# A change to a kernel

A Trainium2 kernel in raw Bass. Each change is traced through the code before it is run; then its result is given, and at the end why.

## The inputs

From the reference program:

~~~python
kernel_name = 'mk_xattn_seq_d4_seqx_r8_5ddc14'
~~~

The reference program's inputs, by name, type and shape:

~~~text
x: float32 [4, 256, 256]
ctx_2048: float32 [4, 256, 256]
mask_BxS2_bf1: bool [4, 256]
mask_BxS2_ik0: int32 [4, 256]
mask_Bx1xSxS2_ff0: float32 [4, 1, 256, 256]
L0_xattn_ln1_scale: float32 [256]
L0_xattn_ln1_offset: float32 [256]
L0_xattn_wq1: float32 [256, 2048]
L0_xattn_bq1: float32 [2048]
L0_xattn_wk1: float32 [256, 2048]
L0_xattn_bk1: float32 [2048]
L0_xattn_wv1: float32 [256, 2048]
L0_xattn_bv1: float32 [2048]
L0_xattn_wo1: float32 [2048, 256]
L0_xattn_bo1: float32 [256]
L0_xattn_bias_k1: float32 [1, 1, 16, 128]
L0_xattn_bias_v1: float32 [1, 1, 16, 128]
L0_xattn_ln2_scale: float32 [256]
L0_xattn_ln2_offset: float32 [256]
L0_xattn_wq2: float32 [256, 2048]
L0_xattn_bq2: float32 [2048]
L0_xattn_wk2: float32 [256, 2048]
L0_xattn_bk2: float32 [2048]
L0_xattn_wv2: float32 [256, 2048]
L0_xattn_bv2: float32 [2048]
L0_xattn_wo2: float32 [2048, 256]
L0_xattn_bo2: float32 [256]
L0_xattn_bias_k2: float32 [1, 1, 16, 128]
L0_xattn_bias_v2: float32 [1, 1, 16, 128]
L0_xattn_ln_mlp_scale: float32 [256]
L0_xattn_ln_mlp_offset: float32 [256]
L0_xattn_w_fc1: float32 [256, 1024]
L0_xattn_b_fc1: float32 [1024]
L0_xattn_w_fc2: float32 [1024, 256]
L0_xattn_b_fc2: float32 [256]
L1_xattn_ln1_w: float32 [256]
L1_xattn_ln1_b: float32 [256]
L1_xattn_q_w: float32 [256, 256]
L1_xattn_q_b: float32 [256]
L1_xattn_k_w: float32 [256, 256]
L1_xattn_k_b: float32 [256]
L1_xattn_v_w: float32 [256, 256]
L1_xattn_v_b: float32 [256]
L1_xattn_cproj_w: float32 [256, 256]
L1_xattn_cproj_b: float32 [256]
L1_xattn_ln2_w: float32 [256]
L1_xattn_ln2_b: float32 [256]
L1_xattn_fc_w: float32 [256, 1024]
L1_xattn_fc_b: float32 [1024]
L1_xattn_proj_w: float32 [1024, 256]
L1_xattn_proj_b: float32 [256]
L2_xattn_q_w: float32 [256, 256]
L2_xattn_q_b: float32 [256]
L2_xattn_kv_w: float32 [256, 512]
L2_xattn_kv_b: float32 [512]
L2_xattn_out_w: float32 [256, 256]
L2_xattn_out_b: float32 [256]
L2_xattn_postnorm_w: float32 [256]
L2_xattn_mlp_w1: float32 [256, 1024]
L2_xattn_mlp_b1: float32 [1024]
L2_xattn_mlp_w2: float32 [1024, 256]
L2_xattn_mlp_b2: float32 [256]
L3_xattn_Wq: float32 [256, 256]
L3_xattn_bq: float32 [256]
L3_xattn_Wk: float32 [256, 64]
L3_xattn_bk: float32 [64]
L3_xattn_Wv: float32 [256, 64]
L3_xattn_bv: float32 [64]
L3_xattn_Wo: float32 [256, 256]
L3_xattn_bo: float32 [256]
L3_xattn_gamma: float32 [256]
L3_xattn_beta: float32 [256]
~~~

## The kernel

This version passes the check below. Parts that the changes do not touch are left out, as marked.

~~~python
import math
from contextlib import ExitStack
import concourse.bass as bass
from concourse import mybir
F32 = mybir.dt.float32
F32R = mybir.dt.float32r
BF16 = mybir.dt.bfloat16
ALU = mybir.AluOpType
ACT = mybir.ActivationFunctionType
AX = mybir.AxisListType
NB = 4
TOK = 256
CH = 2048
NI = 128
SC = 1.0 / float(128.0 ** 0.5)
# ... lines 16 to 23 left out
class Waits:
    def __init__(self, engine):
        self.engine, self.made = engine, {}
    def wait_ge(self, sem, value):
        if value > self.made.get(sem.name, 0):
            self.engine.wait_ge(sem, value)
            self.made[sem.name] = value
def f32(ap):
    return ap.bitcast(F32)
COLS = {}
def _cols():
    at = 0
# ... lines 36 to 55 left out
NROW = len(ROWS)
QSCALE = {18: 0.25, 21: 1.0 / 16.0, 24: 8.0 ** -0.5}
# ... lines 58 to 83 left out
def mm3(pe, o, wh, wl, xh, xl, first, last, skip=False):
    pe.matmul(o, wh, xh, start=first, stop=False, skip_group_check=skip)
    pe.matmul(o, wh, xl, start=False, stop=False, skip_group_check=skip)
    return pe.matmul(o, wl, xh, start=False, stop=last, skip_group_check=skip)
def ln_stats(dve, w, S, tag, k, src, scr, rms=False):
# ... lines 89 to 99 left out
def ln_rsqrt(pool, w, S, tag, k, scr, eps, neghalf, rms=False):
# ... lines 101 to 109 left out
def ln_norm(dve, w, S, tag, k, src, scr, rms=False):
# ... lines 111 to 162 left out
class Common:
    def __init__(self, nc, top, dram):
        self.nc, self.dram = nc, dram
        self.S = Sems(nc, top)
# ... lines 167 to 185 left out
    def col(self, name, i, j=0, n=1):
        at = COLS[name, i][0] + j
        return self.cols[:, at:at + n]
def piece_sp(c, k):
    S, r, p = c.S, k % 4, PIECES[k]
# ... lines 191 to 197 left out
def piece_parts(c, k):
# ... lines 199 to 203 left out
    _, chunk, slot, j = p
    scale = (SC if chunk < 16 else QSCALE.get(chunk, 1.0)) if j == 0 else 1.0
    w = c.W[slot]
    return src, w[:, 512 * j:512 * j + 512], w[:, CH + 512 * j:CH + 512 * j + 512], scale
def piece_act(c, k):
    S, w = c.S, c.act_w
    src, hi, lo, scale = piece_parts(c, k)
# ... lines 211 to 218 left out
    if scale != 1.0:
        c.act.activation(hi, src, ACT.Identity, scale=scale).then_inc(S["act_split"])
    else:
        c.act.copy(hi, src).then_inc(S["act_split"])
def piece_dve(c, k):
    S, w = c.S, c.dve_w
    src, hi, lo, scale = piece_parts(c, k)
# ... lines 226 to 231 left out
def piece_pool(c, k):
    S, w = c.S, c.pool_w
    src, hi, lo, scale = piece_parts(c, k)
# ... lines 235 to 246 left out
        self.hTh, self.hTl = sb("mhTh", [128, 2, 512], F32R), sb("mhTl", [128, 2, 512], F32R)
# ... lines 248 to 263 left out
    S, w = c.S, c.pe_w
# ... lines 265 to 274 left out
def mlp_ahead_dve(c, s, b, x):
    S, dve, w, m, scr = c.S, c.dve, c.dve_w, s.m, s.scr(c, b)
    src = s.src[:, 2 * b:2 * b + 2, :]
    if x == "stats":
        w.wait_ge(S[s.n_src[0]], s.n_src[1] + b)
        ln_stats(dve, w, S, "ln", s.ln + b, src, scr, s.rms)
    elif x == "norm":
        ln_norm(dve, w, S, "ln", s.ln + b, src, scr, s.rms)
    elif x == "scale":
        w.wait_ge(S["m_hT"], 4 * m + b + 1)
        for d in range(2):
            ps = s.M[b][:, d * 256:d * 256 + 256]
            if s.rms:
                z = dve.tensor_scalar(scr["xn"][:, d, :], ps, c.col("m_s", m, d), None, ALU.mult)
            else:
                z = dve.tensor_scalar(scr["xn"][:, d, :], ps, c.col("m_s", m, d), c.col("m_o", m, d), ALU.mult,
                                      ALU.add)
        z.then_inc(S["m_hf"])
    elif x == "parts":
# ... lines 294 to 296 left out
def mlp_sp(c, s, prev, nxt):
    sp, w, S = c.sp, c.sp_w, c.S
    before_end(c, w, prev)
    sp.dma_start(s.b2[:], c.dram["rows"][s.row]).then_inc(S["ld_b2"], 16)
    if s.m:
        spread_done(c, w, s.m)
    for i in sorted(s.pieces):
# ... lines 304 to 311 stand in the diff
    def fc1(i):
        g, f = i // 8, i % 8
        W = c.W[s.wa]
# ... lines 315 to 329 left out
    def fc2(i):
        g, f = i // 8, i % 8
        W = c.W[s.wb]
        w.wait_ge(S["m_gl"], 16 * m + i + 1)
        split_done(S, w, chunk_done(cb, f // 2))
        if f == 0:
# ... lines 336 to 341 left out
            else:
                w.wait_ge(S["t_ex"], prev.o["ex"] + prev.all("ex"))
                if g == 1:
                    w.wait_ge(S["t_os"], prev.o["os"] + prev.all("os"))
                    w.wait_ge(S["h_y"], 4 * prev.l)
# ... lines 347 to 352 left out
    for i in range(17):
# ... lines 354 to 360 left out
        for b, x in NORMS.get(i, ()):
            if x == "turn":
                if b == 2 and m == 0:
                    w.wait_ge(S["dve_ot"], NI)
# ... lines 365 to 372 stand in the diff
        f, I = i % 8, 16 * m + i
        w.wait_ge(S["m_f1"], I + 1)
        w.wait_ge(S["m_gl"], I - 1)
        act.activation(s.G[:, i % 2, :], s.F[i % 2][:], s.gelu, bias=c.col("m_b1", m, f)).then_inc(S["m_gelu"])
    before_end(c, w, prev)
    for i in range(17):
        if i < 16:
            gelu(i)
        for k in s.pieces.get(i, ()):
            piece_act(c, k)
        if m:
            for x in prev.post_at(i):
                heads_post_act(c, prev, 3, x)
# ... lines 386 to 393 stand in the diff
        I = 16 * m + i
        w.wait_ge(S["m_gelu"], I + 1)
# ... lines 396 to 400 left out
    def residual(i):
        g = i // 8
        for b in (2 * g, 2 * g + 1):
# ... lines 404 to 406 left out
            dve.tensor_tensor(Xb, s.A2[g][b % 2][:].rearrange("p (a b) -> p a b", a=2), Xb, ALU.add
                              ).then_inc(S["m_x"])
    before_end(c, w, prev)
    for i in range(17):
        if i < 16:
            gelu_parts(i)
        for k in s.pieces.get(i, ()):
# ... lines 414 to 416 left out
        if m:
            for x in prev.post_at(i):
# ... lines 419 to 426 stand in the diff
        w.wait_ge(S["ln_xn"], s.ln + b + 1)
        w.wait_ge(S["ld_b2"], 16 * (m + 1))
# ... lines 429 to 432 left out
    for i in range(17):
        for b, x in NORMS.get(i, ()):
            if x == "stats":
# ... lines 436 to 439 left out
        if i == 2:
            out_bias(2)
# ... lines 442 to 449 stand in the diff
    else:
        w.wait_ge(c.S["t_pv"], prev.o["pv"] + prev.all("pv"))
        w.wait_ge(c.S["t_os"], prev.o["os"] + prev.all("os"))
def mlp_end(c, w, m):
    S = c.S
    w.wait_ge(S["m_f2"], 16 * m + 16)
    w.wait_ge(S["m_gelu"], 16 * m + 16)
    w.wait_ge(S["m_x"], 4 * m + 4)
    w.wait_ge(S["m_xb"], 4 * m + 4)
    if m:
        w.wait_ge(S["h_y"], 4 * m)
# ... lines 461 to 465 left out
AHEAD = {114: [(0, "stats")], 115: [(0, "norm")], 116: [(0, "turn"), (0, "scale")], 118: [(0, "parts")],
         119: [(1, "stats")], 120: [(1, "norm")], 121: [(1, "turn"), (1, "scale")], 128: [(1, "parts")]}
# ... lines 468 to 477 left out
        self.nm, self.ls, self.rl = (sb(n, [128, 4, 2]) for n in ("nm", "ls", "rl"))
# ... lines 479 to 486 left out
def attn_sp(c, s):
    S, sp, w, dram = c.S, c.sp, c.sp_w, c.dram
# ... lines 489 to 507 left out
    sp.dma_start(s.bo[:], dram["rows"][ROWS["bo0"]]).then_inc(S["ld_bo"], 16)
    for t in range(NI + 4):
# ... lines 510 to 517 left out
        if t == 48:
            w.wait_ge(S["pool_xb"], 4)
            sp.dma_start(s.bo[:], dram["rows"][ROWS["bo1"]]).then_inc(S["ld_bo"], 16)
def attn_pe(c, s, nxt):
    S, pe, w = c.S, c.pe, c.pe_w
    def warm(n, bank):
        for _ in range(n):
# ... lines 525 to 530 left out
    def queries_keys(i):
# ... lines 532 to 538 left out
        for d in range(2):
            at = d * 256 + o
# ... lines 541 to 544 left out
        for d in range(2):
            at = 512 + d * 256 + o
# ... lines 547 to 549 left out
    def values(i):
        a, b, h = dec(i)
        p, t = h // 2, i % 2
        W = c.W[p]
# ... lines 554 to 556 left out
        for d in range(2):
            t0, at = b * 256 + t * 128, 1024 + d * 256
# ... lines 559 to 589 left out
    def project(i):
        a, b, h = dec(i)
        n, p = i // 16, h // 2
        W, o = c.W[p], 1536 + (h % 2) * 256
        w.wait_ge(S["dve_ot"], i + 1)
        split_done(S, w, chunk_done(8 * a + p, 3))
        if h == 0:
            w.wait_ge(S["dve_x"], n)
        for t in range(2):
            m = mm3(pe, s.accB[:, t * 256:t * 256 + 256], s.OTh[:, t * 128:t * 128 + 128],
                    s.OTl[:, t * 128:t * 128 + 128], W[:, o:o + 256], W[:, CH + o:CH + o + 256],
                    h == 0 and t == 0, h == 15, skip=True)
        m.then_inc(S["pe_w"])
# ... lines 603 to 630 left out
def attn_act(c, s, nxt):
    S, act, w = c.S, c.act, c.act_w
    def tokens_high(n):
        w.wait_ge(S["dve_hf"], n + 1)
        w.wait_ge(S["pe_qk"], 16 * (n - 1))
        act.copy(c.hTh[:, :, (n % 2) * 256:(n % 2) * 256 + 256], s.scr["xn"][:]).then_inc(S["act_hhi"])
# ... lines 637 to 662 left out
    def heads_out(i):
# ... lines 664 to 666 left out
        act.activation(s.OTh[:], s.OTB[:, 0:256], ACT.Identity, bias=c.col("bias_v", a, h)).then_inc(S["act_ot"])
# ... lines 668 to 696 left out
def attn_dve(c, s, nxt):
    S, dve, w = c.S, c.dve, c.dve_w
# ... lines 699 to 701 left out
    def stats(n):
# ... lines 703 to 707 left out
    def norm(n):
# ... lines 709 to 718 left out
    def tokens_low(n):
        w.wait_ge(S["act_hhi"], n + 1)
        x = slice((n % 2) * 256, (n % 2) * 256 + 256)
        dve.tensor_tensor(c.hTl[:, :, x], xn[:], f32(c.hTh[:, :, x]), ALU.subtract).then_inc(S["dve_hlo"])
# ... lines 723 to 738 left out
    def values_less(m):
        vb = s.VB[:].rearrange("p (a b) -> p a b", a=2)
# ... lines 741 to 748 left out
    def sums(i):
# ... lines 750 to 752 left out
        dve.reciprocal(s.rl[:, r, :], s.ls[:, r, :]).then_inc(S["dve_rl"])
# ... lines 754 to 767 left out
    def key_biases(a):
# ... lines 769 to 773 left out
        dve.tensor_copy(s.BK[:, :, 0, 0], c.col("bias_k", a, 0, 16)).then_inc(S["dve_bk1"])
# ... lines 775 to 781 left out
    for a in range(2):
        dve.tensor_scalar(s.bqs[:, a, :], c.col("bq", a, 0, 16), SC, None, ALU.mult).then_inc(S["dve_bqs"])
# ... lines 784 to 830 left out
def attn_pool(c, s, nxt):
    S, pool, w = c.S, c.pool, c.pool_w
# ... lines 833 to 860 left out
    for t in range(NI + 4):
# ... lines 862 to 876 left out
        for b, x in AHEAD.get(t, ()):
            if x == "stats":
                mlp_rsqrt(c, nxt, b)
def attn_end(c, w):
    S = c.S
# ... lines 882 to 892 left out
MEET = {1: (2, 2), 2: (2, 4), 3: (1, 1)}
KEPT = {1: 8, 2: 7, 3: 6}
TILE_COUNTS = {"s": (64, 128, 128), "mx": (64, 128, 256), "st": (64, 128, 128), "ex": (64, 128, 128),
               "pv": (16, 16, 32), "os": (16, 16, 32), "g": (16, 32, 32)}
IN_MLP = {1: {0: ["mask"], 4: ["maskrow"], 6: ["k0", "k1", "kh", "kl"], 7: ["v0", "v1", "va", "k_out", "mask_out"],
              8: ["stats"], 9: ["norm"], 10: ["turn", "scale"], 11: ["th", "tl"], 12: ["q0", "q1", "qh", "ql"],
              13: ["q_out", "stats+"], 14: ["norm+"]},
          2: {0: ["mask"], 4: ["maskrow"], 6: ["k0", "k1", "kh", "kl"], 7: ["v0", "v1", "va", "k_out", "mask_out"],
              9: ["turn", "th", "tl"], 10: ["q0", "q1", "qh", "ql"], 11: ["q_out", "x0", "x1", "xh", "xl"],
# ... lines 902 to 925 stand in the diff
    def __init__(self, c, l, sl, n_x, Y):
        self.l, self.W, self.n_x, self.Y = l, c.W[sl], n_x, Y
# ... lines 928 to 931 left out
        self.G, self.L = GROUP[l], LAG[l]
        self.NR, self.NV = RING[l]
        self.P, self.KP = nh // 2, nkv if l == 3 else nkv // 2
        self.N = NB * self.P
        self.WD = WIDTH[l]
        self.TB = 2 * self.P * self.units // self.WD
        self.T = NB * self.TB
# ... lines 939 to 943 left out
        self.o = {n: sum(k[:l - 1]) for n, k in TILE_COUNTS.items()}
        self.SB, self.STB, self.OB, self.MB, self.RB, self.PB = c.B[1:3], c.B[3:5], c.B[0], c.B[5], c.B[6], c.B[7]
        self.n_po = 2 * (nh // 16)
        self.qh, self.ql, self.kh, self.kl = (c.stage[:, n, :].bitcast(F32R).rearrange("p (a b) -> p a b", a=2)
# ... lines 948 to 956 left out
    def take_first(self, c):
# ... lines 958 to 963 left out
        else:
            self.mask = c.dram[f"mask{self.l}"]
            self.mraw = sb("mraw", [128, 2, 256], self.mask.dtype)
            self.mrow = sb("mrow", [128, 2, self.NK], F32R)
        if self.l == 2:
            self.xh, self.xl = sb("xh", [128, 2, 256], F32R), sb("xl", [128, 2, 256], F32R)
        self.vb, self.ob = sb("vb", [128, 256]), sb("ob", [128, 256])
        self.qbs = sb("qbs", [128, 2])
    def take_rest(self, c):
# ... lines 973 to 976 left out
        self.PT = [sb("PT", [128, self.nkt, 256]) for _ in range(self.NPT)]
        self.nm = sb("nm", [128, 4, self.G, 2])
        self.np = sb("np", [128, 2, 2, 2, self.G // 2, 2], F32R)
        self.rows = sb("rows", [128, 2, 128], F32R)
# ... lines 981 to 987 left out
        self.rl = sb("rl", [128, 2, self.nh])
        self.OTh, self.OTl = sb("OTh", [128, 2, 256], F32R), sb("OTl", [128, 2, 256], F32R)
# ... lines 990 to 1009 stand in the diff
        return self.T + self.L + sum(MEET[self.l])
    def unit(self, n):
        return n // 2 // self.units, n // 2 % self.units, n % 2
    def in_step(self, n):
        return range(self.WD * n, self.WD * n + self.WD) if 0 <= n < self.T else ()
    def pk(self, b):
        return 4 * (self.l - 1) + b
# ... lines 1017 to 1022 left out
    def turns_at(self, n):
        g, r = divmod(n - TURN[self.l] + 1, self.G * self.units // self.WD)
        return [g - 1] if r == 0 and 0 < g <= 2 * self.N // self.G else []
    def attends_at(self, n):
        off, parts = MEET[self.l]
        g, k = divmod(n - self.L - off + 1, self.four)
        m = self.nkt // parts
        return [(g - 1, m * k + e) for e in range(m)] if 0 < g <= self.N // 2 and k < parts else []
# ... lines 1031 to 1033 left out
    S = c.S
# ... lines 1035 to 1049 left out
def ones_queries(c, s, j):
    if s.l != 3 and j < s.NR:
        c.act.copy(s.Q[j][:], c.units[:].unsqueeze(1).broadcast_to([128, s.P, 256]))
def ones_values(c, s, j):
    n = s.nkt * s.nkv * 32 // 256
    c.act.copy(s.V[j][:].rearrange("p a b c -> p (a b c)").rearrange("p (a b) -> p a b", b=256),
               c.units[:].unsqueeze(1).broadcast_to([128, n, 256])).then_inc(c.S["ones_qv"])
# ... lines 1057 to 1063 stand in the diff
    else:
        w.wait_ge(S["m_hf"], 4 * (l - 1) + 4)
        return
    if before == "t" and l == 1:
        w.wait_ge(S["h_hf"], b + 1)
    elif before == "t":
        w.wait_ge(S["h_lo"], k + 1)
    elif before == "v":
        w.wait_ge(S["v0"], k + 1)
    elif before == "w":
        w.wait_ge(S["v1"], b + 1)
    elif before == "x":
        w.wait_ge(S["lx"], b + 1)
    else:
        w.wait_ge(S["l" + before], k + 1)
def heads_prep_sp(c, s, b, x):
    S, sp, w, dram, l = c.S, c.sp, c.sp_w, c.dram, s.l
# ... lines 1081 to 1086 left out
    def spread(P, rows, dst, n, sem):
        for y in range(2):
            at = slice(64 * y + n, 64 * y + n + 3 * d - 2, 3)
            src = P[64 * y:64 * y + 64] if rows == 128 else P[0:64, 0, :]
            sp.dma_start(f32(dst[at]), f32(src)).then_inc(S[sem], 16)
# ... lines 1092 to 1097 left out
    elif x == "mask":
        if b >= 2:
            w.wait_ge(S["mask_row"], s.pk(b) - 1)
        sp.dma_start(s.mraw[:, j, :], s.mask[b]).then_inc(S[f"ld_mask{j}"], 16)
        if b == 0:
            sp.dma_start(s.vb[:], dram["rows"][ROWS[f"vb{l}"]]).then_inc(S["ld_vb"], 16)
            sp.dma_start(s.ob[:], dram["rows"][ROWS[f"ob{l}"]]).then_inc(S["ld_ob"], 16)
    if x == "mask" and l == 3 and b == 0:
        sp.dma_start(s.vb[:], dram["rows"][ROWS[f"vb{l}"]]).then_inc(S["ld_vb"], 16)
        sp.dma_start(s.ob[:], dram["rows"][ROWS[f"ob{l}"]]).then_inc(S["ld_ob"], 16)
    elif x == "mask_out":
        w.wait_ge(S["mask_row"], s.pk(b) + 1)
        slot_free()
        for y in range(2):
            at = 64 * y + 3 * d
            sp.dma_start(f32(s.K[r][at:at + 1]), f32(s.mrow[0:s.KP, j, :])).then_inc(S[f"dma_mask{j}"], 16)
    elif x == "q_out":
        slot_free()
        w.wait_ge(S["hq"], s.pk(b) + 1)
        spread(s.qh, 128, s.Q[r], 0, "dma_hq")
        spread(s.qh, 128, s.Q[r], 1, "dma_hq")
        w.wait_ge(S["lq"], s.pk(b) + 1)
        spread(s.ql, 128, s.Q[r], 2, "dma_lq")
    elif x == "k_out":
        slot_free()
        rows, K = 64 if l == 3 else 128, s.K[r][:, :, 0:256]
        w.wait_ge(S["hk"], s.pk(b) + 1)
        spread(s.kh, rows, K, 0, "dma_hk")
        spread(s.kh, rows, K, 2, "dma_hk")
        w.wait_ge(S["lk"], s.pk(b) + 1)
        spread(s.kl, rows, K, 1, "dma_lk")
    elif x == "x_out":
        slot_free()
        K = s.K[r][:, :, 256:512]
        w.wait_ge(S["hx"], b + 1)
        spread(s.xh, 128, K, 0, "dma_hx")
        spread(s.xh, 128, K, 2, "dma_hx")
        w.wait_ge(S["lx"], b + 1)
        spread(s.xl, 128, K, 1, "dma_lx")
def heads_prep_pe(c, s, b, x):
    S, pe, w, l, W, ps = c.S, c.pe, c.pe_w, s.l, s.W, s.PB
    hTh, hTl, ctx = c.hTh[:, :, 0:256], c.hTl[:, :, 0:256], slice(b * 256, b * 256 + 256)
# ... lines 1140 to 1146 stand in the diff
                    rh[:, e, :], rl[:, e, :], e == 0, e == 1)
        return z
    def k_at(m, e):
        return 512 + e * 256 + m * 128 if l != 3 else 1024 + e * 64
    def values(lh, ll, t0, t):
        wd = s.nkv * s.d
        for e in range(2):
            o = 1024 + e * 256 if l != 3 else 1152 + e * 64
            k = slice(t0 + t * 128, t0 + t * 128 + 128)
            z = mm3(pe, ps[:, t * 256:t * 256 + wd], lh[:, e, k], ll[:, e, k], W[:, o:o + wd],
                    W[:, CH + o:CH + o + wd], e == 0, e == 1)
        return z
    if x == "turn":
        prep_bank_free(s, w, S, b, "t")
        if l == 1:
            w.wait_ge(S["ln_xn"], 13 + b)
            turn4(pe, ps, c.scr["xn"], c.ident).then_inc(S["h_T"])
        else:
            w.wait_ge(S[s.n_x[0]], s.n_x[1] + b)
            turn4(pe, ps, c.X[:, 2 * b:2 * b + 2, :], c.ident).then_inc(S["h_T"])
    elif x in ("q0", "q1"):
        weights()
        prep_bank_free(s, w, S, b, "q")
        w.wait_ge(S["h_lo"], s.pk(b) + 1)
        z = project(lambda m, e: e * 256 + m * 128, hTh, hTl, int(x[1]))
        if x == "q1":
            z.then_inc(S["pq"])
    elif x in ("k0", "k1"):
        weights()
        prep_bank_free(s, w, S, b, "k")
        z = project(k_at, c.CTh[:, :, ctx], c.CTl[:, :, ctx], int(x[1]))
        if x == "k1" or l == 3:
            z.then_inc(S["pk"])
    elif x in ("v0", "v1"):
        weights()
        prep_bank_free(s, w, S, b, "v")
        z = values(c.CTh, c.CTl, b * 256, int(x[1]))
# ... lines 1184 to 1192 stand in the diff
        prep_bank_free(s, w, S, b, "w")
        w.wait_ge(S["h_lo"], s.pk(b) + 1)
        z = values(hTh, hTl, 0, int(x[1]) - 2)
        if x == "v3":
            z.then_inc(S["pe_v1"])
# ... lines 1198 to 1209 stand in the diff
            w.wait_ge(S["m_f1"], 16 * (l - 1) + 8)
        else:
            w.wait_ge(S["pq"], s.pk(b))
            if l == 2:
                w.wait_ge(S["px"], b)
                w.wait_ge(S["pe_v1"], b)
    if x == "th" and l == 1:
        w.wait_ge(S["h_hf"], b + 1)
        tokens_free()
        act.copy(hTh, c.scr["xn"][:]).then_inc(S["h_hi"])
    elif x == "th":
        w.wait_ge(S["h_T"], s.pk(b) + 1)
        tokens_free()
        act.copy(hTh, s.PB[:].rearrange("p (a b) -> p a b", a=2)).then_inc(S["h_hi"])
    elif x == "qh":
        w.wait_ge(S["qbs"], l)
        high("q", s.pk(b), lambda m: s.qbs[:, m:m + 1], s.qh, 128, 2)
    elif x == "kh":
# ... lines 1228 to 1246 stand in the diff
        r, wd = b % s.NV, s.nkv * d
        w.wait_ge(S["ld_vb"], 16 * l)
# ... lines 1249 to 1251 left out
        for t in range(2):
            z = dve.tensor_tensor(s.V[r][:, 2 * half + t, :, 0:d],
                                  s.PB[:, t * 256:t * 256 + wd].rearrange("p (h d) -> p h d", d=d),
                                  s.vb[:, 0:wd].rearrange("p (h d) -> p h d", d=d), ALU.add)
# ... lines 1256 to 1265 left out
    elif x == "stats":
        w.wait_ge(S[s.n_x[0]], s.n_x[1] + b)
        ln_stats(dve, w, S, "ln", 12 + b, Xb, c.scr)
    elif x == "norm":
        ln_norm(dve, w, S, "ln", 12 + b, Xb, c.scr)
    elif x == "scale":
        w.wait_ge(S["h_T"], b + 1)
        for e in range(2):
            z = dve.tensor_scalar(c.scr["xn"][:, e, :], s.PB[:, e * 256:e * 256 + 256], c.col("l_s", 1, e),
                                  c.col("l_o", 1, e), ALU.mult, ALU.add)
        z.then_inc(S["h_hf"])
    elif x == "tl":
        w.wait_ge(S["h_hi"], s.pk(b) + 1)
        src = c.scr["xn"][:] if l == 1 else s.PB[:].rearrange("p (a b) -> p a b", a=2)
        dve.tensor_tensor(hTl, src, f32(hTh), ALU.subtract).then_inc(S["h_lo"])
    elif x == "ql":
        low("q", s.pk(b), lambda m: s.qbs[:, m:m + 1], s.qh, s.ql, 128, 2)
    elif x == "kl":
        rows = 64 if l == 3 else 128
        if b == 0:
# ... lines 1286 to 1292 stand in the diff
    elif x == "vb":
        w.wait_ge(S["pe_v1"], b + 1)
# ... lines 1295 to 1304 stand in the diff
            pool.memset(f32(s.mrow[:]), 0.0).then_inc(S["mrow0"])
            w.wait_ge(S["mrow0"], 1)
        if b >= 2:
            w.wait_ge(S[f"dma_mask{j}"], 32 * (2 * (l - 1) + b // 2))
        pool.tensor_scalar(s.mrow[:, j, 0:256], s.mraw[:, j, :], 0.0, BIG, ALU.is_equal, ALU.mult
                           ).then_inc(S["mask_row"])
    elif x == "stats":
        ln_rsqrt(pool, w, S, "ln", 12 + b, c.scr, 1e-5, c.neghalf)
    elif x == "th":
        if l == 1:
            w.wait_ge(S["ln_xn"], 13 + b)
        else:
            w.wait_ge(S["h_T"], s.pk(b) + 1)
        w.wait_ge(S["ld_ob"], 16 * l)
        for t in range(2):
            z = pool.tensor_tensor(s.Y[:, 2 * b + t, :], c.X[:, 2 * b + t, :], s.ob[:], ALU.add)
        z.then_inc(S["h_xb"])
def heads_post_pe(c, s, b, x):
    S, pe, w, l, W = c.S, c.pe, c.pe_w, s.l, s.W
    nh, j = s.nh, b % 2
    if x[:2] == "po":
        q = int(x[2:])
        t, u = s.po_at(b, q)
        w.wait_ge(S["t_os"], s.o["os"] + (b + 1) * (nh // 4) - (4 if l == 3 and b == 3 and u == 0 else 0))
# ... lines 1329 to 1334 stand in the diff
        z.then_inc(S["h_po"])
    elif x == "onT":
        w.wait_ge(S["h_on"], s.po(b + 1, 0))
        turn4(pe, s.MB, s.On, c.ident).then_inc(S["h_onT"])
    elif x in ("c0", "c1"):
        t = int(x[1])
        w.wait_ge(S["h_otl"], s.pk(b) + 1)
        oo = 1536 if l != 3 else 512
        for e in range(2):
            o = oo + e * 256
            z = mm3(pe, s.MB[:, t * 256:t * 256 + 256], s.OTh[:, e, t * 128:t * 128 + 128],
# ... lines 1346 to 1348 left out
def heads_post_act(c, s, b, x):
    S, w = c.S, c.act_w
    if x == "oth":
        w.wait_ge(S["h_onT"], s.pk(b) + 1)
        w.wait_ge(S["h_c"], s.pk(b))
        c.act.copy(s.OTh[:], s.MB[:]).then_inc(S["h_oth"])
def heads_post_dve(c, s, b, x):
    S, dve, w, d, nh = c.S, c.dve, c.dve_w, s.d, s.nh
    if x[:2] == "on" and x != "onT":
        q = int(x[2:])
        t, u = s.po_at(b, q)
        v = s.MB[:].rearrange("p (h c) -> p h c", c=32)
        rl = s.rl[:, t, 16 * u:16 * u + 16]
        w.wait_ge(S["h_po"], s.po(b, q) + 1)
        w.wait_ge(S["h_onT"], s.pk(b))
        dve.reciprocal(rl, v[:, :, d]).then_inc(S["h_rl"])
        w.wait_ge(S["h_rl"], s.po(b, q) + 1)
        dve.tensor_tensor(s.On[:, t, 16 * d * u:16 * d * u + 16 * d].rearrange("p (h d) -> p h d", d=d),
                          v[:, :, 0:d], rl.unsqueeze(2).broadcast_to([128, 16, d]), ALU.mult).then_inc(S["h_on"])
    elif x == "otl":
        w.wait_ge(S["h_oth"], s.pk(b) + 1)
        w.wait_ge(S["h_c"], s.pk(b))
        dve.tensor_tensor(s.OTl[:], s.MB[:].rearrange("p (a b) -> p a b", a=2), f32(s.OTh[:]), ALU.subtract
                          ).then_inc(S["h_otl"])
    elif x == "y":
        Yb = s.Y[:, 2 * b:2 * b + 2, :]
        w.wait_ge(S["h_c"], s.pk(b) + 1)
        w.wait_ge(S["h_xb"], s.pk(b) + 1)
        dve.tensor_tensor(Yb, s.MB[:].rearrange("p (a b) -> p a b", a=2), Yb, ALU.add).then_inc(S["h_y"])
    elif x == "fstats":
        w.wait_ge(S["h_y"], s.pk(b) + 1)
# ... lines 1380 to 1384 left out
    S, pool, w = c.S, c.pool, c.pool_w
# ... lines 1386 to 1398 left out
def close_pe(c, s):
    S, pe, w, W, P = c.S, c.pe, c.pe_w, s.W, s.pk(3)
    def keep_busy(n):
        for _ in range(n):
            pe.matmul(s.OB[:, 0:256], c.units[:, 0:128], c.units[:], start=True, stop=True)
    w.wait_ge(S["t_os"], s.o["os"] + s.all("os"))
# ... lines 1405 to 1411 left out
    w.wait_ge(S["v0"], P + 1)
# ... lines 1413 to 1419 left out
    for t in range(2):
        w.wait_ge(S["h_otl"], P + 1 + t)
# ... lines 1422 to 1426 left out
def close_act(c, s):
    S, w, P = c.S, c.act_w, s.pk(3)
    w.wait_ge(S["h_c"], P)
    for t in range(2):
        k = slice(t * 128, t * 128 + 128)
        w.wait_ge(S["h_onT"], P + 1 + t)
        c.act.copy(s.OTh[:, :, k], (s.PB, s.RB)[t][:, 0:256].rearrange("p (a b) -> p a b", a=2)).then_inc(S["h_oth"])
def close_dve(c, s):
    S, dve, w, d, P = c.S, c.dve, c.dve_w, s.d, s.pk(3)
    scr = c.scr
    st, mv, rs = scr["st"], scr["mv"], scr["rs"]
    def divided(t):
        v = (s.MB, s.RB)[t][:].rearrange("p (h c) -> p h c", c=32)
        rl = s.rl[:, t, 16:32]
        w.wait_ge(S["h_po"], s.po(3, 2 + t) + 1)
        dve.reciprocal(rl, v[:, :, d]).then_inc(S["h_rl"])
        w.wait_ge(S["h_rl"], s.po(3, 2 + t) + 1)
        dve.tensor_tensor(s.On[:, t, 16 * d:32 * d].rearrange("p (h d) -> p h d", d=d), v[:, :, 0:d],
                          rl.unsqueeze(2).broadcast_to([128, 16, d]), ALU.mult).then_inc(S["h_on"])
    def low(t):
        k = slice(t * 128, t * 128 + 128)
        w.wait_ge(S["h_oth"], P + 1 + t)
        dve.tensor_tensor(s.OTl[:, :, k], (s.PB, s.RB)[t][:, 0:256].rearrange("p (a b) -> p a b", a=2),
                          f32(s.OTh[:, :, k]), ALU.subtract).then_inc(S["h_otl"])
    def moments(t):
        X = s.Y[:, 6 + t, :]
        w.wait_ge(S["h_c"], P + 1 + t)
        w.wait_ge(S["h_xb"], P + 1)
        dve.tensor_tensor(X, s.SB[t][:, 0:256], X, ALU.add).then_inc(S["h_y"])
        w.wait_ge(S["h_y"], P + 1 + t)
# ... lines 1457 to 1471 left out
    w.wait_ge(S["h_onT"], P)
    for t in range(2):
        divided(t)
    w.wait_ge(S["h_c"], P)
    for t in range(2):
        low(t)
# ... lines 1478 to 1484 left out
    S, pool, w = c.S, c.pool, c.pool_w
# ... lines 1486 to 1492 left out
    S, sp, w = c.S, c.sp, c.sp_w
# ... lines 1494 to 1496 left out
def heads_sp(c, s):
    S, sp, w, dram, l = c.S, c.sp, c.sp_w, c.dram, s.l
    mlp_end(c, w, l - 1)
    if l == 3:
# ... lines 1501 to 1508 stand in the diff
            w.wait_ge(S["f_out"], b + 1)
            sp.dma_start(dram["out"][b].rearrange("(t p) d -> p t d", p=128), s.Yo[:, b % 2]
                         ).then_inc(S[f"st_out{b % 2}"], 16)
# ... lines 1512 to 1515 left out
def heads_pe(c, s, nxt):
    S, pe, w, l = c.S, c.pe, c.pe_w, s.l
    nh, nkt = s.nh, s.nkt
    def ready(b):
        for x in "qk":
            w.wait_ge(S["dma_h" + x], 64 * (s.pk(b) + 1))
            w.wait_ge(S["dma_l" + x], 32 * (s.pk(b) + 1))
# ... lines 1523 to 1527 left out
    def by_query(n):
        p, u, y = s.unit(n)
        q, r = p % s.P, p // s.P % s.NR
        at = slice(64 * y, 64 * y + s.R)
        w.wait_ge(S["t_mx"], s.o["mx"] + (n - 1) * (2 if l == 3 else 1))
        if l == 2:
            pe.matmul(s.SB[y][:], s.Q[r][at, q, u * 128:u * 128 + 128], s.K[r][at, q, :], start=True, stop=True
# ... lines 1535 to 1540 left out
    def by_key(n, e):
        p, u, y = s.unit(n)
        q, r, g = p % s.P, p // s.P % s.NR, 2 * p // s.G
        at, o = slice(64 * y, 64 * y + s.R + 2), (2 * u + e) * 128
        w.wait_ge(S[f"dma_rows{g % 2}"], 32 * ((s.o["g"] + g) // 2 + 1))
        w.wait_ge(S["t_ex"], s.o["ex"] + n - 1)
        if n < 2:
            w.wait_ge(S["m_x"], 4 * (l - 1) + 2)
# ... lines 1549 to 1577 left out
    def attend(gi, k):
        b, g = gi // (nh // 4), gi % (nh // 4)
        i0 = 4 * gi
        w.wait_ge(S["v0"], s.pk(b) + 1)
        if l == 2:
            w.wait_ge(S["v1"], b + 1)
        w.wait_ge(S["t_ex"], s.o["ex"] + (i0 + 4) * s.units)
        w.wait_ge(S["t_os"], s.o["os"] + gi)
        if gi == 0:
            w.wait_ge(S["m_x"], 4 * (l - 1) + 3)
# ... lines 1588 to 1594 left out
        w.wait_ge(S["t_rows"], s.o["g"] + g)
        pe.transpose(s.RB[0:4 * s.G, 0:128], f32(s.np[:, g % 2]).rearrange("p y a q t -> p (y a q t)"), c.ident[:]
                     ).then_inc(S["t_rT"])
# ... lines 1598 to 1609 stand in the diff
        keep_busy(n)
        queries(n, 0)
        if l == 3:
            queries(n, 1)
        keys(n - s.L)
        for g in s.turns_at(n):
            turn_maxima(g)
        for gi, k in s.attends_at(n):
            attend(gi, k)
# ... lines 1619 to 1626 stand in the diff
                if b == 0:
                    w.wait_ge(S["v0"] if l == 1 else S["v1"], 4)
                mlp_turn(c, nxt, b)
    if l == 3:
        close_pe(c, s)
def heads_act(c, s, nxt):
    S, act, w, l = c.S, c.act, c.act_w, s.l
# ... lines 1634 to 1640 left out
    def attended(gi):
# ... lines 1642 to 1645 left out
        act.copy(s.OS[:, j, g, :], s.OB[:, 0:256]).then_inc(S["t_os"])
    def maxima_rows(g):
# ... lines 1648 to 1650 left out
        act.copy(s.rows[0:4 * s.G, g % 2, :], s.RB[0:4 * s.G, 0:128]).then_inc(S["t_rows"])
    mlp_end(c, w, l - 1)
    if l == 3:
# ... lines 1654 to 1661 stand in the diff
            ones_queries(c, s, b)
        if tile == "v":
            ones_values(c, s, b)
        b, steps = s.posts_at(n - 1)
        for x in steps:
            heads_post_act(c, s, b, x)
        for b, x in s.norms(n - 1):
            if x == "parts":
# ... lines 1670 to 1673 left out
                mlp_high(c, nxt, b)
        for k in s.in_step(n - s.L):
# ... lines 1676 to 1683 left out
def heads_dve(c, s, nxt):
    S, dve, w, l = c.S, c.dve, c.dve_w, s.l
    def maxima(n):
# ... lines 1687 to 1697 left out
        else:
            j = i // s.nh % 2
            w.wait_ge(S[f"ld_m3{j}"], 16 * (i // s.nh // 2 + 1))
            for e in range(2):
                w.wait_ge(S["t_mx"], s.o["mx"] + 2 * i + e - 3)
                dve.tensor_tensor_reduce(out=s.Em[:, (2 * i + e) % 4], in0=s.SB[y][:, e * 256:e * 256 + 256],
                                         in1=s.M3[:, j, e, :], scale=-1.0, scalar=3.4e38, op0=ALU.add,
                                         op1=ALU.min, accum_out=nm[:, e:e + 1]).then_inc(S["t_mx"])
    mlp_end(c, w, l - 1)
# ... lines 1707 to 1714 stand in the diff
            heads_post_dve(c, s, b, x)
        for b, x in s.norms(n - 1):
            mlp_ahead_dve(c, nxt, b, x)
# ... lines 1718 to 1721 left out
def heads_pool(c, s, nxt):
    S, pool, w, l = c.S, c.pool, c.pool_w, s.l
# ... lines 1724 to 1730 left out
    def maxima_rows(g):
        b, pair, n = g * s.G // s.nh, g * s.G % s.nh // 2, s.G // 2
        w.wait_ge(S["t_rows"], s.o["g"] + g + 1)
        for y in range(2):
            at = 64 * y + s.R
            pool.dma_start(f32(s.Q[b % s.NR][at:at + 2, pair:pair + n, :]),
                           f32(s.rows[4 * n * y:4 * n * y + 4 * n, g % 2, :])).then_inc(S[f"dma_rows{g % 2}"], 16)
    mlp_end(c, w, l - 1)
    ones_keys(c, s, 1)
    for n in range(s.steps()):
        for g in s.turns_at(n - 1):
            maxima_rows(g)
        for g in s.turns_at(n):
# ... lines 1744 to 1751 stand in the diff
            heads_post_pool(c, s, b, x)
        for b, x in s.norms(n - 2):
            if x == "stats":
                mlp_rsqrt(c, nxt, b)
    if l == 3:
        close_pool(c, s)
def program(nc, x_in, ctx_in, mask1, mask2, mask3, mask3t, wts, cols_in, rows_in, vrows, ident_in, out):
    dram = {"x": x_in, "ctx": ctx_in, "mask1": mask1, "mask2": mask2, "mask3": mask3, "mask3t": mask3t, "wts": wts,
            "cols": cols_in, "rows": rows_in, "vrows": vrows, "ident": ident_in, "out": out}
    with ExitStack() as top:
        c = Common(nc, top, dram)
        S, sb = c.S, c.tiles()
        c.X = sb("X", [128, NB * 2, 256])
# ... lines 1765 to 1769 left out
        c.hTh, c.hTl = sb("hTh", [128, 2, 512], F32R), sb("hTl", [128, 2, 512], F32R)
        c.scr = ln_scratch(sb, "")
        c.CTh, c.CTl = sb("CTh", [128, 2, NB * TOK], F32R), sb("CTl", [128, 2, NB * TOK], F32R)
# ... lines 1773 to 1776 left out
        mlps = [Mlp(c, 0, ACT.Gelu, 0, 1, ROWS["b2_0"], c.X, False, ("dve_x", 5), {}),
                Mlp(c, 1, ACT.Gelu_apprx_tanh, 3, 4, ROWS["b2_1"], c.X, False, ("h_y", 1), {0: [92, 93], 1: [94, 95]})]
# ... lines 1779 to 1788 left out
        for l in (1, 2, 3):
# ... lines 1790 to 1816 left out
            nxt = mlps[l] if l < 3 else None
# ... lines 1818 to 1824 left out
def layouts(i):
    import numpy as np
    A = {n: np.asarray(v) for n, v in i.items()}
# ... lines 1828 to 1830 left out
    for a in (1, 2):
        wq, wk, wv, wo = (A[f"L0_xattn_{n}{a}"] for n in ("wq", "wk", "wv", "wo"))
        for p in range(8):
            parts = [dt(w[:, 256 * p:256 * p + 256]).reshape(128, 512) for w in (wq, wk, wv)]
# ... lines 1835 to 1876 left out
    kb = np.zeros((128, 2), np.float32)
# ... lines 1878 to 1882 left out
    rows = np.stack([A["L0_xattn_bo1"], A["L0_xattn_bo2"], A["L0_xattn_b_fc2"], A["L1_xattn_v_b"],
                     A["L1_xattn_cproj_b"], A["L1_xattn_proj_b"], kvb[1::2], A["L2_xattn_out_b"],
                     A["L2_xattn_mlp_b2"], vb3, A["L3_xattn_bo"], A["L3_xattn_gamma"], A["L3_xattn_beta"]])
    rows = np.ascontiguousarray(np.broadcast_to(rows[:, None, :], (NROW, 128, 256)))
# ... lines 1887 to 1908 left out
~~~

## The check

Each version is built for the chip and then run in the instruction-level simulator with its race detector on. The run must end, and the outputs must be finite and agree with the reference within bounds. A version can fail by a data race, a semaphore race, a deadlock, NaN or inf, wrong values, a read of memory that it has not written, or a refusal by the build. The simulator fills memory that was never written with NaN and refuses most reads of bytes that still belong to an earlier tile.

## Change 1, to the kernel above

~~~diff
--- before.py
+++ after.py
@@ -304,8 +304,8 @@
         for k in s.pieces[i]:
             piece_sp(c, k)
     for i in range(17):
-        for x in nxt.during(i):
-            heads_prep_sp(c, nxt, 0, x)
+        for b, x in nxt.during(i):
+            heads_prep_sp(c, nxt, b, x)
 def mlp_pe(c, s, prev, nxt):
     S, pe, w, m = c.S, c.pe, c.pe_w, s.m
     ca, cb = 16 + {0: 0, 1: 3, 2: 6}[m], 16 + {0: 1, 1: 4, 2: 7}[m]
@@ -365,8 +365,8 @@
                 elif b == 2:
                     w.wait_ge(S["t_rows"], prev.o["g"] + prev.all("g"))
                 mlp_turn(c, s, b)
-        for x in nxt.during(i):
-            heads_prep_pe(c, nxt, 0, x)
+        for b, x in nxt.during(i):
+            heads_prep_pe(c, nxt, b, x)
 def mlp_act(c, s, prev, nxt):
     S, act, w, m = c.S, c.act, c.act_w, s.m
     def gelu(i):
@@ -386,8 +386,8 @@
         for b, x in NORMS.get(i, ()):
             if x == "parts":
                 mlp_high(c, s, b)
-        for x in nxt.during(i):
-            heads_prep_act(c, nxt, 0, x)
+        for b, x in nxt.during(i):
+            heads_prep_act(c, nxt, b, x)
 def mlp_dve(c, s, prev, nxt):
     S, dve, w, m = c.S, c.dve, c.dve_w, s.m
     def gelu_parts(i):
@@ -419,8 +419,8 @@
                 heads_post_dve(c, prev, 3, x)
         for b, x in NORMS.get(i, ()):
             mlp_ahead_dve(c, s, b, x)
-        for x in nxt.during(i):
-            heads_prep_dve(c, nxt, 0, x)
+        for b, x in nxt.during(i):
+            heads_prep_dve(c, nxt, b, x)
 def mlp_pool(c, s, prev, nxt):
     S, pool, w, m = c.S, c.pool, c.pool_w, s.m
     def out_bias(b):
@@ -442,8 +442,8 @@
             ones_first(c, nxt)
         if i == 6:
             out_bias(3)
-        for x in nxt.during(i):
-            heads_prep_pool(c, nxt, 0, x)
+        for b, x in nxt.during(i):
+            heads_prep_pool(c, nxt, b, x)
 def before_end(c, w, prev):
     if prev is None:
         attn_end(c, w)
@@ -902,24 +902,25 @@
               12: ["x_out", "v2", "v3", "vb"]},
           3: {3: ["mask"], 6: ["k0", "kh", "kl"], 7: ["v0", "v1", "va", "k_out"], 8: ["maskparts"],
               9: ["turn", "th", "tl"], 10: ["q0", "q1", "qh", "ql"], 11: ["q_out"]}}
-IN_LAYER = {1: {0: ["mask", "turn", "scale"], 1: ["th"], 2: ["tl", "k0"], 3: ["k1", "kh", "maskrow"],
-                4: ["kl", "k_out"], 5: ["q0", "mask_out"], 6: ["q1", "qh"], 7: ["ql", "q_out"], 9: ["v0"],
-                10: ["v1", "va"], 12: ["stats+"], 14: ["norm+"]},
-            2: {0: ["mask", "turn", "th"], 1: ["tl", "maskrow"], 3: ["q0"], 4: ["q1", "qh"], 5: ["ql"], 7: ["k0"],
-                8: ["k1", "kh"], 9: ["kl"], 11: ["x0"], 12: ["x1", "xh"], 13: ["xl"],
-                16: ["mask_out", "q_out", "k_out", "x_out"], 22: ["v0"], 23: ["v1", "va"], 26: ["v2"],
-                27: ["v3", "vb"]},
+IN_LAYER = {1: {0: ["mask", "v0-"], 1: ["v1-", "va-", "th"], 2: ["tl"], 3: ["maskrow"], 4: ["k0"], 5: ["k1", "kh", "mask_out"],
+                6: ["kl", "k_out"], 8: ["q0"], 9: ["q1", "qh"], 10: ["ql", "q_out"], 11: ["stats+"], 13: ["norm+"],
+                15: ["turn+", "scale+"]},
+            2: {0: ["mask", "turn", "th"], 1: ["tl", "maskrow"], 4: ["q0"], 5: ["q1", "qh"], 6: ["ql"], 12: ["k0"],
+                13: ["k1", "kh"], 14: ["kl", "x0"], 15: ["x1", "xh"], 16: ["xl", "mask_out", "q_out", "k_out"],
+                17: ["x_out"], 20: ["v0"], 21: ["v1", "va"], 28: ["v2"], 29: ["v3", "vb"]},
             3: {0: ["mask", "turn", "th", "tl"], 2: ["q0"], 3: ["q1", "qh", "ql"], 5: ["k0", "kh", "kl"],
                 6: ["q_out", "k_out"], 8: ["v0", "v1", "va"], 10: ["maskparts"]}}
-HELD = {1: ("kvtq", "tkqv"), 2: ("kvtqxw", "tqkxvw"), 3: ("kvtq", "tqkv")}
-POSTS = {1: [["po0", "on0"], ["po1", "on1"], ["onT", "oth"], ["otl"], ["c0"], ["c1", "y"]],
-         2: [["po0", "on0"], [], ["po1", "on1"], [], ["onT", "oth"], ["otl"], [], ["c0"], ["c1", "y"]],
-         3: [["po0", "on0"], ["po1", "on1"], ["po2", "on2"], ["po3", "on3"], ["onT", "oth", "otl"], [],
-             ["c0", "c1", "y"], ["fstats"], ["fnorm"]]}
+ON_PE = {"turn", "q0", "q1", "k0", "k1", "x0", "x1", "v0", "v1", "v2", "v3"}
+HELD = {1: ("kvtq", "tkqv"), 2: ("kvtqxw", "tqkvw"), 3: ("kvtq", "tqkv")}
+POSTS = {1: {0: ["po0", "on0"], 4: ["po1", "on1"], 8: ["onT", "oth"], 9: ["otl"], 14: ["c0"], 15: ["c1", "y"]},
+         2: {2: ["po0", "on0"], 3: ["po1", "on1"], 5: ["onT", "oth"], 6: ["otl"], 18: ["c0"], 19: ["c1", "y"]},
+         3: {0: ["po0", "on0"], 1: ["po1", "on1"], 2: ["po2", "on2"], 3: ["po3", "on3"], 4: ["onT", "oth", "otl"],
+             6: ["c0", "c1", "y"], 7: ["fstats"], 8: ["fnorm"]}}
+SOONER = {1: 2, 2: 0, 3: 0}
 POSTS_LAST = {9: ["po0", "on0"], 10: ["po1", "on1"]}
 POSTS_MLP = [["po0", "on0"], ["po1", "on1"], ["onT", "oth", "otl"], ["c0", "c1", "y"]]
 NEXT_NORMS = {1: {0: [(0, "stats")], 2: [(0, "norm")], 4: [(0, "turn"), (0, "scale")], 6: [(0, "parts")],
-                  8: [(1, "stats")], 10: [(1, "norm")], 12: [(1, "turn"), (1, "scale")], 14: [(1, "parts")]},
+                  15: [(1, "stats")], 17: [(1, "norm")], 19: [(1, "turn"), (1, "scale")], 21: [(1, "parts")]},
               2: {2: [(0, "stats")], 5: [(0, "norm")], 8: [(0, "turn"), (0, "scale")], 11: [(0, "parts")],
                   14: [(1, "stats")], 17: [(1, "norm")], 20: [(1, "turn"), (1, "scale")], 23: [(1, "parts")]}}
 class Heads:
@@ -990,20 +991,29 @@
         if self.l == 3:
             self.gam, self.bet = sb("gam", [128, 256]), sb("bet", [128, 256])
             self.Yo = sb("Yo", [128, 2, 2, 256])
+    def x_bank(self, b):
+        return self.MB if b else self.PB
     def all(self, n):
         return TILE_COUNTS[n][self.l - 1]
+    def chosen(self, b, steps):
+        steps = [(b + (x[-1] == "+") - (x[-1] == "-"), x.rstrip("+-")) for x in steps]
+        return [(b, x) for b, x in steps if b < NB]
     def during(self, i):
-        return IN_MLP[self.l].get(i, ())
+        return self.chosen(0, IN_MLP[self.l].get(i, ()))
     def preps(self, n):
-        b = n // self.TB + 1
-        return (b, IN_LAYER[self.l].get(n % self.TB, ())) if 0 < b < NB else (0, ())
+        if not 0 <= n < self.T:
+            return []
+        at = self.chosen(n // self.TB + 1, IN_LAYER[self.l].get(n % self.TB, ()))
+        if self.l == 1 and n == 0:
+            at = at + [(1, "turn"), (1, "scale")]
+        return [(b, x) for b, x in at if b > 0]
     def norms(self, n):
-        return NEXT_NORMS[self.l].get(n - 3 * self.TB, ()) if self.l < 3 else ()
+        return NEXT_NORMS[self.l].get(n - 3 * self.TB, []) if self.l < 3 else []
     def posts_at(self, n):
-        b, k = divmod(n - self.L - sum(MEET[self.l]) + 1, self.TB)
+        b, k = divmod(n - self.L - sum(MEET[self.l]) + 1 + SOONER[self.l], self.TB)
         if self.l == 3 and b == 3 and k in POSTS_LAST:
             return 3, POSTS_LAST[k]
-        return (b - 1, POSTS[self.l][k]) if 0 < b < NB and k < len(POSTS[self.l]) else (0, ())
+        return (b - 1, POSTS[self.l].get(k, ())) if 0 < b < NB else (0, ())
     def post_at(self, i):
         return POSTS_MLP[i] if i < len(POSTS_MLP) else ()
     def steps(self):
@@ -1057,7 +1067,20 @@
 def prep_bank_free(s, w, S, b, x):
     l, k = s.l, s.pk(b)
     order = HELD[l][min(b, 1)]
-    if x != order[0]:
+    if l == 1 and b:
+        if x == "t":
+            before, k = "q", k - 1
+        elif x == "q":
+            before = "k"
+        elif x == "v" and b + 1 < NB:
+            before, b = "t", b + 1
+        elif x == "v":
+            before = "q"
+        elif b == 1:
+            before = "t"
+        else:
+            before, k = "v", k - 1
+    elif x != order[0]:
         before = order[order.index(x) - 1]
     elif b:
         before, k, b = HELD[l][min(b - 1, 1)][-1], k - 1, b - 1
@@ -1140,7 +1163,7 @@
     def weights():
         for j in range(3 if l == 3 else 4):
             split_done(S, w, chunk_done(s.ch, j))
-    def project(at, rh, rl, m):
+    def project(at, rh, rl, m, ps=s.PB):
         for e in range(2):
             o = at(m, e)
             z = mm3(pe, ps[:, m * 256:m * 256 + 256], W[:, o:o + 128], W[:, CH + o:CH + o + 128],
@@ -1184,9 +1207,15 @@
         if x == "v1":
             z.then_inc(S["pe_v0"])
     elif x in ("x0", "x1"):
-        prep_bank_free(s, w, S, b, "x")
+        if b:
+            w.wait_ge(S["m_x"], 4 * l)
+            w.wait_ge(S["lx"], b)
+            if b == 3:
+                w.wait_ge(S["h_y"], s.pk(0) + 1)
+        else:
+            prep_bank_free(s, w, S, b, "x")
         w.wait_ge(S["h_lo"], s.pk(b) + 1)
-        z = project(k_at, hTh, hTl, int(x[1]))
+        z = project(k_at, hTh, hTl, int(x[1]), s.x_bank(b))
         if x == "x1":
             z.then_inc(S["px"])
     elif x in ("v2", "v3"):
@@ -1198,12 +1227,12 @@
 def heads_prep_act(c, s, b, x):
     S, act, w, l = c.S, c.act, c.act_w, s.l
     hTh = c.hTh[:, :, 0:256]
-    def high(name, idx, bias, P, rows, n):
+    def high(name, idx, bias, P, rows, n, ps=s.PB):
         w.wait_ge(S["p" + name], idx + 1)
         split_done(S, w, STAGED[l])
         w.wait_ge(S["dma_h" + name], 64 * idx)
         for m in range(n):
-            z = act.activation(P[0:rows, m, :], s.PB[0:rows, m * 256:m * 256 + 256], ACT.Identity, bias=bias(m))
+            z = act.activation(P[0:rows, m, :], ps[0:rows, m * 256:m * 256 + 256], ACT.Identity, bias=bias(m))
         z.then_inc(S["h" + name])
     def tokens_free():
         if b == 0:
@@ -1228,19 +1257,15 @@
         rows = 64 if l == 3 else 128
         high("k", s.pk(b), lambda m: c.col("kb", l, m)[0:rows], s.kh, rows, s.nm_t)
     elif x == "xh":
-        high("x", b, lambda m: c.col("kb", l, m), s.xh, 128, 2)
+        high("x", b, lambda m: c.col("kb", l, m), s.xh, 128, 2, s.x_bank(b))
 def heads_prep_dve(c, s, b, x):
     S, dve, w, l, d, nh = c.S, c.dve, c.dve_w, s.l, s.d, s.nh
-    if x in ("stats+", "norm+"):
-        if b + 1 == NB:
-            return
-        b, x = b + 1, x[:-1]
     j, Xb, hTh, hTl = b % 2, c.X[:, 2 * b:2 * b + 2, :], c.hTh[:, :, 0:256], c.hTl[:, :, 0:256]
-    def low(name, idx, bias, H, L, rows, n):
+    def low(name, idx, bias, H, L, rows, n, ps=s.PB):
         w.wait_ge(S["h" + name], idx + 1)
         w.wait_ge(S["dma_l" + name], 32 * idx)
         for m in range(n):
-            z = dve.scalar_tensor_tensor(out=L[0:rows, m, :], in0=s.PB[0:rows, m * 256:m * 256 + 256], scalar=bias(m),
+            z = dve.scalar_tensor_tensor(out=L[0:rows, m, :], in0=ps[0:rows, m * 256:m * 256 + 256], scalar=bias(m),
                                          in1=f32(H[0:rows, m, :]), op0=ALU.add, op1=ALU.subtract)
         z.then_inc(S["l" + name])
     def values(half):
@@ -1286,7 +1311,7 @@
             dve.tensor_scalar(s.qbs[:], c.col("qb", l, 0, 2), QSCALE[s.ch], None, ALU.mult).then_inc(S["qbs"])
         low("k", s.pk(b), lambda m: c.col("kb", l, m)[0:rows], s.kh, s.kl, rows, s.nm_t)
     elif x == "xl":
-        low("x", b, lambda m: c.col("kb", l, m), s.xh, s.xl, 128, 2)
+        low("x", b, lambda m: c.col("kb", l, m), s.xh, s.xl, 128, 2, s.x_bank(b))
     elif x == "va":
         w.wait_ge(S["pe_v0"], s.pk(b) + 1)
         values(0)
@@ -1295,10 +1320,6 @@
         values(1)
 def heads_prep_pool(c, s, b, x):
     S, pool, w, l, j = c.S, c.pool, c.pool_w, s.l, b % 2
-    if x == "stats+":
-        if b + 1 == NB:
-            return
-        b, x = b + 1, "stats"
     if x == "maskrow":
         w.wait_ge(S[f"ld_mask{j}"], 16 * (2 * (l - 1) + b // 2 + 1))
         if b == 0 and l == 2:
@@ -1329,6 +1350,8 @@
         if q == 0:
             w.wait_ge(S["h_y"], s.pk(b))
             w.wait_ge(S["m_x"], 4 * l)
+            if l == 2:
+                w.wait_ge(S["lx"], min(b + 3, 4))
         w.wait_ge(S["h_on"], s.po(b, q))
         for g in range(4):
             z = pe.transpose(s.MB[:, g * 128:g * 128 + 128], s.OS[:, j, 4 * u + g, t * 128:t * 128 + 128], c.ident[:])
@@ -1501,8 +1524,7 @@
         sp.dma_start(s.gam[:], dram["rows"][ROWS["gamma"]]).then_inc(S["ld_gam"], 16)
         sp.dma_start(s.bet[:], dram["rows"][ROWS["beta"]]).then_inc(S["ld_bet"], 16)
     for n in range(s.steps()):
-        b, steps = s.preps(n)
-        for x in steps:
+        for b, x in s.preps(n):
             heads_prep_sp(c, s, b, x)
         b, steps = s.posts_at(n - 1)
         if "fnorm" in steps:
@@ -1598,12 +1620,14 @@
     def keep_busy(n):
         off, parts = MEET[l]
         g, k = divmod(n - s.L - off + 1, s.four)
-        start, end = n < s.L, n >= s.T
-        if n < 2 or n >= s.T + s.L or g > 0 and 0 < k <= parts or l == 3 and not start:
+        start = n < s.L
+        if n < 2 or n >= s.T or g >= 0 and k <= parts or l == 3 and not start:
+            return
+        if s.posts_at(n)[1] or any(x in ON_PE for b, x in s.preps(n) + s.norms(n)):
             return
         w.wait_ge(S["m_x"], 4 * l)
-        w.wait_ge(S["t_os"], s.o["os"] + max(0, g if k else g - 1))
-        for _ in range(2 if start or end else 1):
+        w.wait_ge(S["t_os"], s.o["os"] + max(0, g))
+        for _ in range(2 if start else 1):
             pe.matmul(s.OB[:].rearrange("p (a b) -> p a b", a=2), c.units[:, 0:128],
                       c.units[:].unsqueeze(1).broadcast_to([128, 2, 256]), start=True, stop=True)
     for n in range(s.steps()):
@@ -1619,8 +1643,7 @@
         b, steps = s.posts_at(n)
         for x in steps:
             heads_post_pe(c, s, b, x)
-        b, steps = s.preps(n)
-        for x in steps:
+        for b, x in s.preps(n):
             heads_prep_pe(c, s, b, x)
         for b, x in s.norms(n):
             if x == "turn":
@@ -1654,8 +1677,7 @@
         w.wait_ge(S["ld_ident"], 16)
         act.copy(s.identR[:], c.ident[:]).then_inc(S["ident_r"])
     for n in range(s.steps()):
-        b, steps = s.preps(n - 1)
-        for x in steps:
+        for b, x in s.preps(n - 1):
             heads_prep_act(c, s, b, x)
         tile, b = ONES_AT[l].get(n, ("", 0))
         if tile == "q":
@@ -1707,8 +1729,7 @@
     for n in range(s.steps()):
         for k in s.in_step(n)[:s.WD - 1]:
             maxima(k)
-        b, steps = s.preps(n - 1)
-        for x in steps:
+        for b, x in s.preps(n - 1):
             heads_prep_dve(c, s, b, x)
         b, steps = s.posts_at(n - 1)
         for x in steps:
@@ -1744,8 +1765,7 @@
             maxima_parts(g)
         if n == 6 and s.NR > 2:
             ones_keys(c, s, 2)
-        b, steps = s.preps(n - 2)
-        for x in steps:
+        for b, x in s.preps(n - 2):
             heads_prep_pool(c, s, b, x)
         b, steps = s.posts_at(n - 1)
         for x in steps:
~~~

### Trace

1. The diff, in order.
- The five `mlp_*` loops take `(b, x)` from `during`.
- `IN_LAYER` is reordered. Layer 1 moves values into the next block (`v0-`, `v1-`, `va-`) and the turn to the block's end (`turn+`, `scale+`). Layer 2 moves q, k, x, v.
- `ON_PE` is new, and `HELD[2]` loses x for b>=1.
- `POSTS` becomes dicts keyed by step, and `SOONER = {1: 2, 2: 0, 3: 0}` is new.
- `NEXT_NORMS[1]` moves batch 1 to 15..21.
- `x_bank`, `chosen`, `during`, `preps`, `norms`, `posts_at` are new or changed.
- `prep_bank_free` gets a layer 1 branch (PSUM bank PB; semaphores h_hf, lk, lq, v0).
- x0/x1, xh, xl use bank MB for b>=1, with waits on m_x, lx, h_y. The post's first transpose gains an lx wait in layer 2.
- The "stats+" special cases are removed.
- `keep_busy` changes when it may write OB. The consumer loops of `preps` change form.

2. Does `chosen` replace the removed suffix handling? In layer 1, `during(13)` gives (0,"q_out"), (1,"stats"); `during(14)` gives (1,"norm"). DVE and Pool now receive b=1 directly, as the deleted lines produced. For `preps`: n=0 has block batch 1, so `v0-` becomes batch 0 and is filtered by `b > 0`, and (1,"turn"), (1,"scale") are appended. n=15 gives (2,"turn"). n=16 gives (2,"mask"), (1,"v0"). n=48 has block batch 4, so only (3,"v0") survives. n=47 gives batch 4, dropped. n=-1 returns []. Every batch gets each step once.

3. PB order in layer 1. PE issues turn(1) at 0, k(1) at 4, q(1) at 8, turn(2) at 15, v(1) at 16, k(2) at 20. The waits are:
- turn(1): `before = "q"`, k-1, so lq>=1.
- k(1): h_hf>=2.
- q(1): lk>=2.
- turn(2): lq>=2.
- v(1): h_hf>=3, through `b + 1`.
- k(2): v0>=2.
- v(3): lq>=4.

Each names the last reader of the previous holder, so PB is guarded.

4. `scr["xn"]` in layer 1: norm(2) on DVE comes from step 13, after tl(1) from step 2, and tl waits h_hi, so ACT's read has ended. scale waits h_T before it overwrites what PE reads. `NEXT_NORMS` starts at 48, after tl(3) from 34. No hazard shows.

5. Next MLP's turn(0) at n=52 waits v0>=4. va(3) belongs to preps(49), which DVE runs at n=50, so it is reachable.

6. Now `posts_at` in layer 1. The constants are MEET[1]=(2,2), so the sum is 4, and SOONER[1]=2. The shape follows from `TILE_COUNTS`: 64 "s" tiles and 16 "pv" groups over four batches, thus 16 units and 4 groups a batch. IN_LAYER keys reach 15 and were 14 before, so TB=16 and the step count per group, `s.four`, is 4 (its defining line is left out, but 16 groups must cover 64 steps).

Old: `n - self.L - 4 + 1` = 16 at n=L+19 gives batch 0's po0. New: `n - self.L - 4 + 1 + 2` = n-L-1, which is 16 at n=L+17. divmod gives b=1, k=0, and `POSTS[1][0]` is `["po0", "on0"]` for batch 0.

7. Where does batch 0's attention finish on PE? `attends_at`: `divmod(n - self.L - off + 1, self.four)` is divmod(n-L-1, 4), returning group g-1 for k<2. Group 3 has g=4, so n-L-1=16 or 17:
- n=L+17, k=0: `(3, m*0+e)`, the first part of group 3's key tiles.
- n=L+18, k=1: the second part.

With off=2 and parts=2, the last part of group 3 lies one step after the new po0.

8. Does po0 require that last part? In `heads_post_pe`: `w.wait_ge(S["t_os"], s.o["os"] + (b + 1) * (nh // 4) - (4 if l == 3 and ...))`. For l=1, b=0, nh=16 and o["os"]=0, this is t_os>=4. The layer 3 reduction does not apply. t_os is incremented by ACT's `attended(gi)`, one `act.copy(s.OS[...], s.OB[:, 0:256])` per group, so the fourth increment belongs to gi=3. ACT's wait lines before that copy are left out. The counts `"pv": (16, ...)` and `"os": (16, ...)` make one pv count per group, four a batch, and a copy of OB is meaningful only after its final part.

9. Could PE pass anyway? PE's step n=L+17 runs in program order: queries, keys, turns, `attend(3, 0)`, then `posts_at(n)` with `heads_post_pe(... "po0")`. The wait sits in PE's own queue. `attend(3, 1)` is emitted in step L+18, behind it. t_os stays at 3: groups 0, 1, 2 ended at L+6, L+10 and L+14. ACT needs group 3's pv, PE needs t_os>=4 to reach it, and no other engine increments t_os. That is a closed cycle for any L. `Waits` does not drop the wait, because 4 exceeds every earlier t_os value made by PE (`attend` for gi=3 asked for 3, and `keep_busy` asks at most g for groups already complete).

10. The other layers as a control. In layer 2, attention's last part is at n-L-1=32+3, that is n=L+36, and po0 is now at n-L-5=32+2, n=L+39, which is later. In layer 3, attention is at n-L=16 and po0 at n-L-1=16, one step later. The old layer 1 had L+18 against L+19. Only SOONER's 2 reverses the order.

11. Layer 2 MB sharing: x(2) on PE is at 46, 47, with xl on DVE at 49. po0(0) at L+39 waits lx>=3, which needs L>=9. LAG is left out, so this stays open. x0(3) at 78 waits h_y for batch 0, issued on DVE at L+57, fine for moderate L. x(1) at 14 waits m_x.

12. `keep_busy` skips when `g >= 0 and k <= parts`, so OB is not written during an attend. Elsewhere it waits t_os for max(0, g), and group g-1 is complete at k=3. The list sum `s.preps(n) + s.norms(n)` joins two lists, which is legal.

13. Weighing: bank rotation and suffixes hold. The layer 2 lag question is met later and is only possible. The layer 1 po0 is certain on the printed arithmetic: PE waits at step L+17 for a copy that needs its own step L+18. The forecast is a deadlock in layer 1, first batch's post.

Verdict before the run: it deadlocks (chance of passing: 6 in 100).

### Result

The version deadlocked.

~~~text
DeadlockException: Deadlock detected!
simulate(): machine quiescent with 48 timeline(s) still parked — deadlock:
  core 0 I-12693: parked on SemWait { wait: SyncWait { sync_type: semaphore, id: 169, ant_name: Some("s_mask_row"), wait_mode: sem_ge_imm, wait_value: Some(4), wait_reg: None }, receive_overhead_ns: 0 }
  core 0 I-13019: parked on SemWait { wait: SyncWait { sync_type: semaphore, id: 197, ant_name: Some("s_t_os"), wait_mode: sem_ge_imm, wait_value: Some(4), wait_reg: None }, receive_overhead_ns: 29 }
  core 0 I-13662: parked on SemWait { wait: SyncWait { sync_type: semaphore, id: 194, ant_name: Some("s_t_st"), wait_mode: sem_ge_imm, wait_value: Some(19), wait_reg: None }, receive_overhead_ns: 8 }
~~~

## Trying a fix

Steps 6 to 9 found it: the parked `s_t_os` wait for 4 is batch 0's `po0`, queued before `attend(3, 1)`. `s_t_st` 19 is the next key tile. Moving only `po0`/`on0` to key 2 puts them at L+19; `SOONER` still advances the later steps.

~~~diff
--- before.py
+++ after.py
@@ -913,5 +913,5 @@
 ON_PE = {"turn", "q0", "q1", "k0", "k1", "x0", "x1", "v0", "v1", "v2", "v3"}
 HELD = {1: ("kvtq", "tkqv"), 2: ("kvtqxw", "tqkvw"), 3: ("kvtq", "tqkv")}
-POSTS = {1: {0: ["po0", "on0"], 4: ["po1", "on1"], 8: ["onT", "oth"], 9: ["otl"], 14: ["c0"], 15: ["c1", "y"]},
+POSTS = {1: {2: ["po0", "on0"], 4: ["po1", "on1"], 8: ["onT", "oth"], 9: ["otl"], 14: ["c0"], 15: ["c1", "y"]},
          2: {2: ["po0", "on0"], 3: ["po1", "on1"], 5: ["onT", "oth"], 6: ["otl"], 18: ["c0"], 19: ["c1", "y"]},
          3: {0: ["po0", "on0"], 1: ["po1", "on1"], 2: ["po2", "on2"], 3: ["po3", "on3"], 4: ["onT", "oth", "otl"],
~~~

At L+19 both parts of group 3 and key tile 19 are queued on PE before `po0`, the distance that passed before the change. `on0` still comes before `po1` at L+21, and `y` does not move, so the next norms keep their order. The remaining risk is a second fault hidden by the early stop, chiefly layer 2's `lx` wait at L+39, which depends on the left-out `LAG`. Chance of passing: 77 in 100.

The patched version passed the check.

The run confirms the cure: with `po0` at L+19, batch 0's wait follows `attend(3, 1)` in the TensorE queue, and layer 2's `lx` wait did not deadlock in the simulator; the patched version was not run on a chip. The patch gives up only the two-step advance of `po0` and `on0` in layer 1. The remaining layer 1 steps stay where the change put them, each later than before it in spite of `SOONER`: `po1` of batch 0, for instance, was at L+20 and is at L+21. No other printed post needs moving.

## Why change 1 failed

One engine's queue runs in issue order, so a wait there for a count that needs work issued later in the same queue can never end. In this code `attended(gi)` on ScalarE raises `t_os` after TensorE's last part of a group. Before the change, the one step between L+18 and L+19 protected `po0`. The Trainium skill's page "Debugging Trainium Hangs" lists unsatisfiable semaphore waits among the usual causes of kernel hangs, so a chip should hang too; the version was not run on one.

The trace in hindsight. The forecast was right, by the real cause. Steps 6 to 9 decided it, and recounted they hold. Step 10 takes the step counts of layers 2 and 3 from lines that are left out. The spacing `s.four` in step 6 and ScalarE's waits in step 8 rested on left-out lines; the failing run's parked `t_os` wait and the pass of the patched version support both. Step 11 left layer 2's `lx` wait open for want of `LAG`. The patched version keeps that wait and layer 2's schedule and does not deadlock, so the doubt closes for the simulator. The failing run alone says nothing of layer 2.

To carry over. When a change moves either side of a wait in a software-pipelined schedule, follow what the wait needs, through other engines too, back to the last work on the waiting engine's own queue. Compute both steps per layer, and check that this work is issued before the wait.
